# A change to a kernel

A Trainium2 kernel in raw Bass. Each change is traced through the code before it is run; then its result is given, and at the end why.

## The inputs

The reference program's inputs, by name, type and shape:

~~~text
x: float32 [128, 128, 128]
adj: float32 [128, 128, 128]
L0_gnn_W_q: float32 [128, 128]
L0_gnn_W_k: float32 [128, 128]
L0_gnn_W_v: float32 [128, 128]
L0_gnn_W_e: float32 [8, 1]
L0_gnn_W_o: float32 [128, 128]
L1_gnn_w_se: float32 [3, 128]
L1_gnn_b_se: float32 [3]
L1_gnn_conv1_w: float32 [128, 128, 1]
L1_gnn_bn1_g: float32 [128]
L1_gnn_bn1_b: float32 [128]
L1_gnn_bn1_m: float32 [128]
L1_gnn_bn1_v: float32 [128]
L1_gnn_conv2_w: float32 [128, 128, 17]
L1_gnn_bn2_g: float32 [128]
L1_gnn_bn2_b: float32 [128]
L1_gnn_bn2_m: float32 [128]
L1_gnn_bn2_v: float32 [128]
L1_gnn_w_msg: float32 [128, 128]
L1_gnn_b_msg: float32 [128]
L1_gnn_w_ih: float32 [384, 256]
L1_gnn_b_ih: float32 [384]
L1_gnn_w_hh: float32 [384, 128]
L1_gnn_b_hh: float32 [384]
L2_gnn_W_w: float32 [128, 128]
L2_gnn_W_b: float32 [128]
L2_gnn_a_w: float32 [256]
L2_gnn_a_b: float32 [1]
L3_gnn_W: float32 [128, 128]
L3_gnn_a: float32 [4, 64]
~~~

## The kernel

This version passes the check below. Parts that the changes do not touch are left out, as marked.

~~~python
from contextlib import ExitStack
import concourse.bass as bass
from concourse import mybir
F32 = mybir.dt.float32
BF16 = mybir.dt.bfloat16
ALU = mybir.AluOpType
ACT = mybir.ActivationFunctionType
AX = mybir.AxisListType.X
N = 128
GB = 4
W = GB * N
GROUPS = N // GB
H0, D0 = 8, 16
H3, D3 = 4, 32
# ... lines 15 to 25 left out
DMA = 16
(C_G1, C_B1, C_M1, C_V1, C_G2, C_B2, C_M2, C_V2, C_BIR, C_BIZ, C_BIN, C_BHR, C_BHZ, C_BHN, C_A1, C_A2,
 C_WB) = range(17)
NCOL = 17
R_WE, R_BM, R_WB, R_AB = 0, H0, H0 + N, H0 + 2 * N
NROW = H0 + 2 * N + 1
WQ, WK, WV, WO, W1, WM, WL2, WL2N, WL3, WL3T, WHH = (N * i for i in range(11))
WIC, WIN, WC2 = N * 13, N * 16, N * 19
NMAT = N * (19 + TAPS)
def build(nc, x_n, x_t, adj_n, adj_t, mats, wse, cols, rows, bse, att3, out):
    with ExitStack() as ctx:
        def sb(name, shape, dt=F32):
            return ctx.enter_context(nc.sbuf_tensor(name, shape, dt))
# ... lines 39 to 43 left out
        col = sb("col", [128, NCOL])
# ... lines 45 to 49 left out
        identb = sb("identb", [128, 128], BF16)
# ... lines 51 to 59 left out
        gb = sb("gb", [128, 2])
# ... lines 61 to 65 left out
        wa2b = sb("wa2b", [128, H3, 128])
        we = rowb[:, 0:H0]
        bmsg = rowb[:, H0:H0 + N]
        bl2 = rowb[:, H0 + N:H0 + 2 * N + 2]
        xn = [sb(f"xn{p}", [128, W]) for p in range(2)]
        xt = [sb(f"xt{p}", [128, W]) for p in range(2)]
# ... lines 72 to 77 stand in the diff
        kh = sb("kh", [128, H0, W])
        vpad = sb("vpad", [128, GB * H0 * 32])
# ... lines 80 to 89 left out
        x1T = sb("x1T", [128, W])
# ... lines 91 to 105 left out
        xcT = sb("xcT", [128, W])
        nmT = sb("nmT", [128, W])
        tr = sb("tr", [128, W])
        tz = sb("tz", [128, W])
        rr = sb("rr", [128, W])
        g1 = sb("g1", [128, W])
        g2 = sb("g2", [128, W])
# ... lines 113 to 121 left out
        hg = sb("hg", [128, GB, HC])
        dn = sb("dn", [128, GB])
# ... lines 124 to 130 stand in the diff
        l3 = sb("l3", [128, 2, W])
        nm3 = sb("nm3", [128, 2, GB])
# ... lines 133 to 137 left out
        o3T = sb("o3T", [128, W])
        r3 = sb("r3", [128, W])
        xo = [sb(f"xo{p}", [128, W]) for p in range(2)]
# ... lines 141 to 144 left out
        S = [ps("S0", [128, W]), ps("S1", [128, W])]
        T = ps("T", [128, W])
        O = ps("O", [128, W])
        M = ps("M", [128, 2, W])
# ... lines 149 to 155 stand in the diff
            x2t_ps x2T_ready h2_ps hb_done eg_ready hg_done num_ps dn_done rdn_done wr_done r2_done
            x3t_ps x3T_ready h3_ps h3_ready o3T_ready o3n_ps r3_done""".split()
        per_head = """kh_ready qk_ps sc_ready nm_ready exp_done rec_done p_ready tr_ps pT_ready pv_ps
            e3_ps z3_ready l3_done nm3_ready exp3_done rec3_done p3_ready tr3_ps pT3_ready pv3_ps""".split()
# ... lines 160 to 162 left out
        stored = [sem("stored0"), sem("stored1")]
# ... lines 164 to 167 left out
        ln_out = [sem(f"ln_out{i}") for i in range(4)]
# ... lines 169 to 175 left out
            return s.unsqueeze(2).broadcast_to([128, GB, N])
        def wait(eng, s, value):
# ... lines 178 to 193 stand in the diff
            def load(t, p):
                for dst, src in ((xt, x_t), (an, adj_n), (xn, x_n)):
                    sp.dma_start(dst[p][:, :], src[:, bass.ds(t * W, W)]).then_inc(loaded[p], DMA)
            def load_t(t, p):
                sp.dma_start(at[p][:, :], adj_t[:, bass.ds(t * W, W)]).then_inc(loaded_t[p], DMA)
            def load_t_next(t, p):
                sp.wait_ge(q["num_ps"], t - 1)
                load_t(t, p)
            def load_next(t, p):
                sp.wait_ge(q["v_ps"], t + 1)
                sp.wait_ge(q["res0_done"], t + 1)
                sp.wait_ge(q["mask3_ready"], t + 1)
                load(t + 2, p)
            def store(t, p):
                sp.wait_ge(ln_out[3], t + 1)
                sp.dma_start(out[:, bass.ds(t * W, W)], xo[p][:, :]).then_inc(stored[p], DMA)
            sp.dma_start(wm[:, 0:WIC], mats[:, 0:WIC]).then_inc(q["wload"], DMA)
            load(0, 0)
            sp.dma_start(col[:, :], cols).then_inc(q["wcol"], DMA)
            sp.dma_start(row[:, :], rows).then_inc(q["wcol"], DMA)
            sp.dma_start(wse_s[:, :], wse).then_inc(q["wcol"], DMA)
            sp.dma_start(bse_s[:, :], bse).then_inc(q["wcol"], DMA)
            sp.wait_ge(q["pads_set"], 1)
            for h in range(H3):
                for j in range(2):
                    sp.dma_start(att[h * D3:(h + 1) * D3, j * H3 + h:j * H3 + h + 1],
                                 att3[h, j * D3:(j + 1) * D3].rearrange("(d o) -> d o", o=1))\
                        .then_inc(q["wcol"], DMA)
            sp.dma_start(wm[:, WIC:NMAT], mats[:, WIC:NMAT]).then_inc(q["wload"], DMA)
            load(1, 1)
            load_t(0, 0)
# ... lines 225 to 240 stand in the diff
        def _(pool):
            pool.memset(ones[:, :], 1.0).then_inc(q["ones_set"], 1)
# ... lines 243 to 253 left out
            pool.affine_select(out=headm[:, :], in_=headm[:, :], compare_op=ALU.is_ge, fill=0.0, base=0,
                               pattern=[[-D0, H0]], channel_multiplier=1).then_inc(q["id_set"], 1)
# ... lines 256 to 258 left out
            pool.affine_select(out=headm[:, :], in_=headm[:, :], compare_op=ALU.is_ge, fill=0.0, base=D0 - 1,
                               pattern=[[D0, H0]], channel_multiplier=-1).then_inc(q["const_set"], 1)
            pool.affine_select(out=sel[:, :], in_=sel[:, :], compare_op=ALU.is_ge, fill=0.0, base=NS - 1,
                               pattern=[[NS, 4]], channel_multiplier=-1).then_inc(q["const_set"], 1)
            pool.tensor_copy(identb[:, :], ident[:, :]).then_inc(q["const_set"], 1)
            pool.wait_ge(q["const_set"], 2)
            pool.tensor_scalar(sel2[:, :], sel[:, 0:1], 2.0, 1.0, ALU.mult, ALU.mult).then_inc(q["const_set"], 1)
            pool.wait_ge(q["wcol"], 12 * DMA)
# ... lines 267 to 272 left out
            def rsqrt(i, u):
                pool.wait_ge(ln_aggr[i], u + 1)
                pool.tensor_tensor(veps[i][:, :], meanv[i][:, :, 1], eps4[:, :], ALU.add)\
                    .then_inc(ln_veps[i], 1)
                pool.wait_ge(ln_veps[i], u + 1)
# ... lines 278 to 295 stand in the diff
                    e, o = xs[:, 6:8], xs[:, 4:6]
                    tt = pool.tensor_tensor
                    tt(xs[:, 0:2].rearrange("p y b i -> p (y b i)"), e.rearrange("p y b i -> p (y b i)"),
                       o.rearrange("p y b i -> p (y b i)"), ALU.subtract)
                    tt(xs[:, 2], e[:, 1], o[:, 0], ALU.subtract)
                    tt(xs[:, 3, :, 0:QP - 1], e[:, 0, :, 1:QP], o[:, 1, :, 0:QP - 1], ALU.subtract)\
                        .then_inc(q["x1_ready"], 1)
                    pool.wait_ge(q["x1_ready"], m + 1)
                    x2l = xs[:, 0:6].rearrange("p (k y) b i -> p k y b i", y=2)
# ... lines 305 to 311 stand in the diff
                    pool.wait_ge(q["em_ready"], m + 1)
                    wait(pool, q["nmp_ps"], m)
                    pool.tensor_tensor(aT[:, :], em[:, :], at[1 - p][:, :], ALU.mult).then_inc(q["aT_done"], 1)
                if l1:
                    pool.wait_ge(q["n_ready"], m + 1)
                    wait(pool, q["y_done"], m)
                    pool.tensor_tensor(dx[:, :], x1T[:, :], nT[:, :], ALU.subtract)
# ... lines 319 to 328 stand in the diff
            mm = nc.tensor.matmul
            pe.wait_ge(q["ones_set"], 1)
            pe.wait_ge(q["wcol"], 12 * DMA)
            pe.wait_ge(q["wload"], 2 * DMA)
            mm(M[:, 0, 0:NROW - 1], ones[0:1, :], row[:, 0:NROW - 1], start=True, stop=True)\
# ... lines 334 to 337 left out
            mm(S[0][:, 0:2 * H3], wm[:, WL3T:WL3T + N], att[:, :], start=True, stop=True).then_inc(q["wa_ps"], 1)
            pe.wait_ge(q["brow_set"], 1)
            mm(S[1][:, 0:2], ones[0:1, :], brow[:, :], start=True, stop=True).then_inc(q["bl2_ps"], 1)
            pe.wait_ge(q["prep"], 1)
            def transpose4(dst, src):
                for b in range(GB):
                    last = nc.tensor.transpose(g(dst, b), g(src, b), ident[:, :])
                return last
# ... lines 346 to 353 stand in the diff
                last.then_inc(q["v_ps"], 1)
            def scores(s, h):
                if h == 0:
                    pe.wait_ge(q["mask0_ready"], s + 1)
                    pe.wait_ge(q["qT_ready"], s + 1)
                pe.wait_ge(q["kh_ready"], 8 * s + h + 1)
                wait(pe, q["sc_ready"], 8 * s + h - 1)
                mm(S[h % 2][:, :], identb[:, :], mask0[:, :], start=True, stop=False, skip_group_check=True)
                for b in range(GB):
                    last = mm(g(S[h % 2], b), g(qT, b), g(kh[:, h, :], b), start=False, stop=True,
                              skip_group_check=True)
                last.then_inc(q["qk_ps"], 1)
            def probs_T(s, h):
                pe.wait_ge(q["p_ready"], 8 * s + h + 1)
                wait(pe, q["pT_ready"], 8 * s + h)
                if h == 0:
                    pe.wait_ge(q["v_ready"], s + 1)
                transpose4(T, p0[:, h % 2, :]).then_inc(q["tr_ps"], 1)
            def values(s, h):
                pe.wait_ge(q["pT_ready"], 8 * s + h + 1)
                if h == 0:
                    wait(pe, q["oT_ready"], s)
# ... lines 376 to 381 left out
            def project_out(s):
                pe.wait_ge(q["oT_ready"], s + 1)
                for b in range(GB):
                    last = mm(g(T, b), g(oT, b), wm[:, WO:WO + N], start=True, stop=True)
                last.then_inc(q["wo_ps"], 1)
# ... lines 387 to 393 left out
            def conv(m, i):
# ... lines 395 to 397 left out
                    products(2, xs[:, 5], ws[2] + [tap(16)], start=True)
                    products(3, xs[:, 5], ws[2] + [tap(16)])
# ... lines 400 to 420 stand in the diff
                    wait(pe, q["g2_done"], m)
                    transpose4(M[:, 0, :], x1).then_inc(q["x1t_ps"], 1)
                if i == 1:
                    pe.wait_ge(q["x1T_ready"], m + 1)
                    wait(pe, ln_out[1], m)
                    mm(M[:, 1, :], wm[:, W1:W1 + N], x1T[:, :], start=True, stop=True).then_inc(q["c1_ps"], 1)
                    mm(M[0:KS, 0, :], wse_s[:, :], x1T[:, :], start=True, stop=True).then_inc(q["d_ps"], 1)
# ... lines 428 to 432 left out
                if i == 3:
                    pe.wait_ge(q["lr_done"], m + 1)
                    pe.wait_ge(q["m1_done"], m + 1)
                    for b in range(GB):
                        last = mm(g(M[:, 0, :], b), g(ll, b), g(lr, b), start=True, stop=True)
                    last.then_inc(q["arg_ps"], 1)
                conv(m, i)
                if i == 6:
                    pe.wait_ge(q["aT_done"], m + 1)
                    pe.wait_ge(q["msg_ready"], m + 1)
# ... lines 443 to 466 stand in the diff
                    for b in range(GB):
                        c = (b % 2) * HC
                        last = mm(L[:, b // 2, c:c + HC], g(x2T, b), l2w[:, :], start=True, stop=True)
                    last.then_inc(q["h2_ps"], 1)
                if i == 3:
                    pe.wait_ge(q["hg_done"], u + 1)
                    for b in range(GB):
# ... lines 474 to 506 stand in the diff
                    for b in range(GB):
                        last = mm(L[32 * h:32 * h + 32, 1, b * N:(b + 1) * N], h3[:, b, h * D3:(h + 1) * D3],
                                  g(pT3[:, h % 2, :], b), start=(b == 0), stop=True, skip_group_check=True)
                    last.then_inc(q["pv3_ps"], 1)
            def layer3_out(u):
# ... lines 512 to 549 stand in the diff
                dst = vpad[:, :].rearrange("p (m e f d) -> p m e f d", e=2, f=2, d=D0)
                fn(dst[:, :, 0, 0, :], src[:, :, 0, :], ACT.Copy)
                fn(dst[:, :, 1, 1, :], src[:, :, 1, :], ACT.Copy).then_inc(q["v_ready"], 1)
            def exps(s, h):
                act.wait_ge(q["nm_ready"], 8 * s + h + 1)
                wait(act, q["p_ready"], 8 * s + h - 1)
                for b in range(GB):
                    last = fn(g(e0[:, h % 2, :], b), g(sc0[:, h % 2, :], b), ACT.Exp, bias=nm0[:, h % 2, b:b + 1],
                              accum_out=sum0[:, h % 2, b:b + 1])
                last.then_inc(q["exp_done"], 1)
            def probs_T(s, h):
                act.wait_ge(q["tr_ps"], 8 * s + h + 1)
                wait(act, q["pv_ps"], 8 * s + h - 1)
                fn(pT0[:, h % 2, :], T[:, :], ACT.Copy).then_inc(q["pT_ready"], 1)
            def layer1(m, i):
                if i == 0:
                    act.wait_ge(q["x1t_ps"], m + 1)
                    wait(act, q["y_done"], m)
                    fn(x1T[:, :], M[:, 0, :], ACT.Copy).then_inc(q["x1T_ready"], 1)
                if i == 1:
# ... lines 570 to 576 left out
                    fn(dd[:, :], M[0:KS, 0, :], ACT.Identity, bias=bse_s[:, :]).then_inc(q["dd_ready"], 1)
                if i == 2:
                    act.wait_ge(q["dd_ready"], m + 1)
                    fn(sql[:, :], dd[:, :], ACT.Square, scale=sel[:, 2:3], bias=sel[:, 1:2])
                    fn(sqr[:, :], dd[:, :], ACT.Square, scale=sel[:, 1:2], bias=sel[:, 2:3])\
# ... lines 582 to 584 left out
                    fn(msg[:, :], m1[:, :], ACT.Relu).then_inc(q["msg_ready"], 1)
                if i == 3:
# ... lines 587 to 610 stand in the diff
                    fn(x2T[:, :], L[:, 0, :], ACT.Copy).then_inc(q["x2T_ready"], 1)
                if i == 1:
# ... lines 613 to 634 stand in the diff
                    wait(act, q["l3_done"], H3 * u + h - 1)
                    for b in range(GB):
# ... lines 637 to 644 stand in the diff
                        last = fn(g(e3[:, h % 2, :], b), g(l3[:, h % 2, :], b), ACT.Exp,
# ... lines 646 to 674 stand in the diff
            v = nc.vector
            dve.wait_ge(q["bn2_"], 1)
            v.tensor_tensor(bns[:, 0:1], bns[:, 0:1], col[:, C_G1:C_G1 + 1], ALU.mult)
            v.tensor_tensor(bns[:, 1:2], bns[:, 1:2], col[:, C_G2:C_G2 + 1], ALU.mult).then_inc(q["bn3_"], 1)
            dve.wait_ge(q["bn3_"], 1)
            v.tensor_tensor(bnt[:, 0:1], bns[:, 0:1], col[:, C_M1:C_M1 + 1], ALU.mult)
            v.tensor_tensor(bnt[:, 1:2], bns[:, 1:2], col[:, C_M2:C_M2 + 1], ALU.mult).then_inc(q["bn3_"], 1)
# ... lines 682 to 691 left out
            v.tensor_copy(brow[:, :], M[0:1, 1, 0:2]).then_inc(q["bn4_"], 1)
            dve.wait_ge(q["bn4_"], 2)
            v.tensor_tensor(brow[:, 0:1], brow[:, 0:1], row[:, R_AB:R_AB + 1], ALU.add).then_inc(q["brow_set"], 1)
# ... lines 695 to 699 left out
            v.tensor_copy(wa2[:, :], S[0][:, H3:2 * H3]).then_inc(q["wa_set"], 1)
# ... lines 701 to 712 left out
            v.tensor_copy(rowb[:, H0 + 2 * N:H0 + 2 * N + 2], S[1][:, 0:2]).then_inc(q["prep"], 1)
            dve.wait_ge(q["prep"], 1)
            def layer_norm(i, u, src):
                for b in range(GB):
                    last = v.bn_stats(stats[i][:, b, :], g(src, b))
                last.then_inc(ln_stats[i], 1)
                dve.wait_ge(q["prep"], 1)
                dve.wait_ge(ln_stats[i], u + 1)
                for b in range(GB):
                    last = v.bn_aggr(meanv[i][:, b, :], stats[i][:, b, :])
                last.then_inc(ln_aggr[i], 1)
            def layer_norm_end(i, u, src, dst):
                dve.wait_ge(ln_rstd[i], u + 1)
                dve.wait_ge(ln_aggr[i], u + 1)
                for b in range(GB):
                    last = v.tensor_scalar(g(dst, b), g(src, b), meanv[i][:, b, 0:1], rstd[i][:, b:b + 1],
                                           ALU.subtract, ALU.mult)
                last.then_inc(ln_out[i], 1)
            def masks(s, p, k):
                dve.wait_ge(loaded[p], (k + 1) * 3 * DMA)
                wait(dve, q["qk_ps"], 8 * s)
# ... lines 734 to 742 stand in the diff
                v.scalar_tensor_tensor(out=sc0[:, h % 2, :], in0=an[p][:, :], scalar=we[:, h:h + 1],
                                       in1=S[h % 2][:, :], op0=ALU.mult, op1=ALU.add).then_inc(q["sc_ready"], 1)
                dve.wait_ge(q["sc_ready"], 8 * s + h + 1)
                v.tensor_reduce(nm0[:, h % 2, :], per(sc0[:, h % 2, :]), AX, ALU.max, negate=True)\
                    .then_inc(q["nm_ready"], 1)
            def norm(s, h):
                dve.wait_ge(q["exp_done"], 8 * s + h + 1)
                v.reciprocal(rec0[:, h % 2, :], sum0[:, h % 2, :]).then_inc(q["rec_done"], 1)
                dve.wait_ge(q["rec_done"], 8 * s + h + 1)
                wait(dve, q["tr_ps"], 8 * s + h - 1)
                v.tensor_tensor(per(p0[:, h % 2, :]), per(e0[:, h % 2, :]), wide(rec0[:, h % 2, :]), ALU.mult)\
                    .then_inc(q["p_ready"], 1)
            def front_end(s, p):
                dve.wait_ge(q["wo_ps"], s + 1)
                wait(dve, ln_out[0], s)
                v.tensor_tensor(r0[:, :], T[:, :], xn[p][:, :], ALU.add).then_inc(q["res0_done"], 1)
                dve.wait_ge(q["res0_done"], s + 1)
                layer_norm(0, s, r0)
            def layer1(m, i):
                if i == 2:
                    dve.wait_ge(q["msg_ps"], m + 1)
                    wait(dve, q["msg_ready"], m)
                    v.tensor_tensor(per(m1[:, :]), per(M[:, 0, :]),
                                    bmsg.unsqueeze(1).broadcast_to([128, GB, N]), ALU.add)\
# ... lines 767 to 770 left out
                    v.scalar_tensor_tensor(out=lr[:, :], in0=dd[:, :], scalar=sel[:, 0:1], in1=sqr[:, :],
# ... lines 772 to 778 stand in the diff
                        last = v.scalar_tensor_tensor(
                            out=phases(vT[:, :])[:, c], in0=phases(M[:, 1, :])[:, c // 2], scalar=bns[:, 1:2],
                            in1=phases(x1T[:, :])[:, c], op0=ALU.mult, op1=ALU.add)
                    last.then_inc(q["v1_done"], 1)
                    dve.wait_ge(q["v1_done"], m + 1)
                    for x in range(2):
                        half = vT[:, :].rearrange("p (b x n) -> p x b n", b=GB, x=2)[:, x]
                        last = v.scalar_tensor_tensor(
# ... lines 787 to 793 stand in the diff
                    v.scalar_tensor_tensor(out=u1[:, :], in0=M[:, 1, :], scalar=bns[:, 1:2], in1=vT[:, :],
                                           op0=ALU.mult, op1=ALU.add).then_inc(q["u_done"], 1)
                if i == 9:
                    dve.wait_ge(q["tr_ready"], m + 1)
                    v.tensor_scalar(rr[:, :], tr[:, :], 0.5, 0.5, ALU.mult, ALU.add).then_inc(q["rr_done"], 1)
# ... lines 799 to 810 stand in the diff
                    v.scalar_tensor_tensor(out=zd[:, :], in0=tz[:, :], scalar=1.0, in1=dx[:, :],
                                           op0=ALU.add, op1=ALU.mult).then_inc(q["zd_done"], 1)
                    dve.wait_ge(q["zd_done"], m + 1)
                    wait(dve, q["yt_ps"], m)
                    v.scalar_tensor_tensor(out=yT[:, :], in0=zd[:, :], scalar=0.5, in1=nx[:, :],
                                           op0=ALU.mult, op1=ALU.add).then_inc(q["y_done"], 1)
                if i == 12:
                    dve.wait_ge(q["yt_ps"], m + 1)
                    layer_norm(1, m, M[:, 1, :])
                if i == 13:
# ... lines 821 to 827 stand in the diff
                    for a in range(2):
                        last = v.tensor_tensor(h2[:, 2 * a:2 * a + 2, :],
                                               L[:, a, 0:2 * HC].rearrange("p (b c) -> p b c", c=HC),
                                               bl2.unsqueeze(1).broadcast_to([128, 2, HC]), ALU.add)
# ... lines 832 to 838 left out
                if i == 3:
# ... lines 840 to 849 left out
                    dve.wait_ge(ln_out[1], u + 1)
                    wait(dve, ln_out[2], u)
                    for b in range(GB):
                        last = v.scalar_tensor_tensor(out=g(r2, b), in0=num[:, b // 2, b % 2, 0:N],
                                                      scalar=wr[:, b:b + 1], in1=g(x2, b),
                                                      op0=ALU.mult, op1=ALU.add)
                    last.then_inc(q["r2_done"], 1)
# ... lines 857 to 875 stand in the diff
                                           in1=z3[:, h % 2, :], op0=ALU.mult, op1=ALU.max)\
                        .then_inc(q["l3_done"], 1)
# ... lines 878 to 897 stand in the diff
                        if i == H0 + 4:
# ... lines 899 to 914 stand in the diff
    import numpy as np
# ... lines 916 to 949 left out
~~~

## The check

Each version is built for the chip and then run in the instruction-level simulator with its race detector on. The run must end, and the outputs must be finite and agree with the reference within bounds. A version can fail by a data race, a semaphore race, a deadlock, NaN or inf, wrong values, a read of memory that it has not written, or a refusal by the build. The simulator fills memory that was never written with NaN and refuses most reads of bytes that still belong to an earlier tile.

## Change 1, to the kernel above

~~~diff
--- before.py
+++ after.py
@@ -72,6 +72,7 @@
         an = [sb(f"an{p}", [128, W]) for p in range(2)]
         at = [sb(f"at{p}", [128, W]) for p in range(2)]
         mask3 = [sb(f"mask3{p}", [128, W], BF16) for p in range(2)]
+        mask3_late = sb("mask3_late", [128, W], BF16)
         mask0 = sb("mask0", [128, W], BF16)
         qT = sb("qT", [128, W])
         kT = sb("kT", [128, W])
@@ -124,7 +125,7 @@
         rdn = sb("rdn", [128, GB])
         wr = sb("wr", [128, GB])
         r2 = sb("r2", [128, W])
-        x3 = sb("x3", [128, W])
+        x3 = [sb(f"x3{p}", [128, W]) for p in range(2)]
         x3T = sb("x3T", [128, W])
         h3 = sb("h3", [128, GB, GC])
         z3 = sb("z3", [128, 2, W])
@@ -149,7 +150,7 @@
         L = ps("L", [128, 2, W])
         names = """wload wcol ones_set pads_set sel_set id_set const_set bn1_ bn2_ bn3_ bn4_ rows_ps rowb_set
             brow_ps brow_set bl2_ps bl2_set wa_ps wa_set wa2b_set prep
-            q_ps k_ps v_ps qT_ready kT_ready v_ready mask0_ready mask3_ready oT_ready wo_ps res0_done
+            q_ps k_ps v_ps qT_ready kT_ready v_ready mask0_ready mask3_ready mask3_kept oT_ready wo_ps res0_done
             x1t_ps x1T_ready c1_ps hp_ready x1_ready x2_ready wsum_set cp_ps v1_done v2_done d_ps dd_ready sq_ready lr_done msg_ps m1_done msg_ready c2_ps
             u_done xc_ready arg_ps em_ready aT_done nmp_ps nmT_ready ghn_ps r_ps tr_ready z_ps tz_ready
             gin_ps rr_done g1_done g2_done n_ready dx_done zd_done y_done yt_ps
@@ -178,16 +179,16 @@
             if isinstance(value, int) and value <= 0:
                 return
             eng.wait_ge(s, value)
+        def phases_of(t):
+            return [not isinstance(t, int) or 0 <= t - d < GROUPS for d in (0, 1, 2, 3, 4, -1)]
         def steps(eng, step):
-            step(0, 0, True, False, False)
-            step(0, 1, True, True, False)
-            step(1, 0, True, True, True)
-            step(1, 1, True, True, True)
-            with eng.Fori(2, GROUPS // 2) as k:
-                step(k, 0, True, True, True)
-                step(k, 1, True, True, True)
-            step(GROUPS // 2, 0, False, True, True)
-            step(GROUPS // 2, 1, False, False, True)
+            for t in range(6):
+                step(t // 2, t % 2, phases_of(t))
+            with eng.Fori(3, GROUPS // 2 - 1) as k:
+                step(k, 0, [True] * 6)
+                step(k, 1, [True] * 6)
+            for t in range(GROUPS - 2, GROUPS + 4):
+                step(t // 2, t % 2, phases_of(t))
         block = ctx.enter_context(nc.Block())
         @block.sync
         def _(sp):
@@ -225,16 +226,20 @@
             load_t(1, 1)
             load_next(0, 0)
             load_next(1, 1)
-            with sp.Fori(1, GROUPS // 2 - 1) as k:
+            for t in (2, 3):
+                load_t_next(t, t % 2)
+                load_next(t, t % 2)
+            store(0, 0)
+            with sp.Fori(2, GROUPS // 2 - 1) as k:
                 for p in range(2):
                     load_t_next(2 * k + p, p)
                     load_next(2 * k + p, p)
-                    store(2 * k + p - 2, p)
+                    store(2 * k + p - 3, 1 - p)
             for t in (GROUPS - 2, GROUPS - 1):
                 load_t_next(t, t % 2)
-                store(t - 2, t % 2)
-            store(GROUPS - 2, 0)
-            store(GROUPS - 1, 1)
+                store(t - 3, 1 - t % 2)
+            for t in range(GROUPS - 3, GROUPS):
+                store(t, t % 2)
             sp.wait_ge(stored[0], DMA * GROUPS // 2)
             sp.wait_ge(stored[1], DMA * GROUPS // 2)
         @block.gpsimd
@@ -278,18 +283,20 @@
                 pool.tensor_tensor(rstd[i][:, :], veps[i][:, :], neghalf[:, :], ALU.pow)\
                     .then_inc(ln_rstd[i], 1)
             def k_heads(s):
-                wait(pool, q["wo_ps"], s)
+                wait(pool, q["qk_ps"], 8 * s)
                 pool.wait_ge(q["kT_ready"], s + 1)
                 pool.tensor_tensor(kh[:, 0, :], kT[:, :], headm[:, 0:1].broadcast_to([128, W]), ALU.mult)\
                     .then_inc(q["kh_ready"], 1)
-                for h in range(1, H0):
+            def k_heads_rest(s, heads):
+                for h in heads:
                     pool.tensor_scalar(kh[:, h, :], kT[:, :], headm[:, h:h + 1], 1.0, ALU.mult, ALU.mult)\
                         .then_inc(q["kh_ready"], 1)
-            def step(k, p, l0, l1, l23):
+            def step(k, p, phases_now):
+                l0, l1, l2, l3, l3e, ahead = phases_now
                 t = 2 * k + p
                 m, u = t - 1, t - 2
-                if l0:
-                    k_heads(t)
+                if l3e:
+                    rsqrt(3, t - 4)
                 if l1:
                     pool.wait_ge(q["hp_ready"], m + 1)
                     wait(pool, q["c2_ps"], m)
@@ -305,7 +312,7 @@
                     tt(xd[:, :, :, :], x2l[:, :, 0], x2l[:, :, 1], ALU.subtract)
                     tt(xf[:, :, :, 0:QP - 1], x2l[:, :, 0, :, 1:QP], x2l[:, :, 1, :, 0:QP - 1], ALU.subtract)\
                         .then_inc(q["x2_ready"], 1)
-                if l23:
+                if l2:
                     rsqrt(2, u)
                 if l1:
                     pool.wait_ge(loaded_t[1 - p], (k + p) * DMA)
@@ -319,10 +326,15 @@
                     pool.tensor_tensor(nx[:, :], x1T[:, :], nT[:, :], ALU.add).then_inc(q["dx_done"], 1)
                 if l0:
                     rsqrt(0, t)
+                if ahead:
+                    k_heads(t + 1)
+                    k_heads_rest(t + 1, range(1, 4))
                 if l1:
                     rsqrt(1, m)
-                if l23:
-                    rsqrt(3, u)
+                if ahead:
+                    k_heads_rest(t + 1, range(4, H0))
+            k_heads(0)
+            k_heads_rest(0, range(1, H0))
             steps(pool, step)
         @block.tensor
         def _(pe):
@@ -346,8 +358,10 @@
             def project(s, p, k):
                 pe.wait_ge(loaded[p], (k + 1) * 3 * DMA)
                 wait(pe, q["sc_ready"], 8 * s)
+                wait(pe, q["pT3_ready"], H3 * (s - 3))
                 mm(S[0][:, :], wm[:, WQ:WQ + N], xt[p][:, :], start=True, stop=True).then_inc(q["q_ps"], 1)
                 mm(S[1][:, :], wm[:, WK:WK + N], xt[p][:, :], start=True, stop=True).then_inc(q["k_ps"], 1)
+            def project_v(s, p):
                 wait(pe, q["res0_done"], s)
                 for b in range(GB):
                     last = mm(g(T, b), g(xt[p], b), wm[:, WV:WV + N], start=True, stop=True)
@@ -400,21 +414,23 @@
                 if i == 3:
                     pe.wait_ge(q["x2_ready"], m + 1)
                     products(0, xs[:, 3], ws[4])
+                if i == 4:
                     products(1, xs[:, 1], ws[3] + [tap(16)])
                     products(2, xd[:, 2], ws[0] + [tap(16)])
                     products(3, xf[:, 2], ws[1]).then_inc(q["cp_ps"], 1)
-                if i == 4:
+                if i == 5:
                     pe.wait_ge(q["v2_done"], m + 1)
                     products(0, xd[:, 1], [tap(4 * c + 1) for c in range(4)], start=True)
                     products(1, xf[:, 1], [tap(4 * c + 3) for c in range(4)])
-                if i == 5:
+                if i == 6:
                     products(2, xd[:, 0], [tap(4 * c) for c in range(5)])
                     products(3, xf[:, 0], [tap(4 * c + 2) for c in range(4)]).then_inc(q["c2_ps"], 1)
-            def gate(bank, j, parts, done):
+            def gate(bank, j, parts, done, first=True):
                 for n, (w, src) in enumerate(parts):
                     last = mm(M[:, bank, :], wm[:, w + j * N:w + (j + 1) * N], src[:, :],
-                              start=(n == 0), stop=(n == len(parts) - 1))
-                last.then_inc(q[done], 1)
+                              start=(first and n == 0), stop=(done is not None and n == len(parts) - 1))
+                if done is not None:
+                    last.then_inc(q[done], 1)
             def layer1(m, i):
                 if i == 0:
                     pe.wait_ge(ln_out[0], m + 1)
@@ -443,24 +459,25 @@
                     for b in range(GB):
                         last = mm(g(M[:, 0, :], b), g(msg, b), g(aT, b), start=True, stop=True)
                     last.then_inc(q["nmp_ps"], 1)
+                if i == 7:
+                    pe.wait_ge(q["nmT_ready"], m + 1)
+                    gate(0, 0, [(WHH, x1T), (WIN, nmT)], None)
                 if i == 8:
-                    pe.wait_ge(q["nmT_ready"], m + 1)
                     pe.wait_ge(q["xc_ready"], m + 1)
-                    gate(1, 0, [(WHH, x1T), (WIC, xcT), (WIN, nmT)], "r_ps")
-                    gate(0, 1, [(WHH, x1T), (WIC, xcT), (WIN, nmT)], "z_ps")
+                    gate(0, 0, [(WIC, xcT)], "r_ps", first=False)
+                    gate(1, 1, [(WHH, x1T), (WIN, nmT), (WIC, xcT)], "z_ps")
                 if i == 9:
                     pe.wait_ge(q["tr_ready"], m + 1)
-                    gate(1, 2, [(WHH, x1T)], "ghn_ps")
+                    gate(0, 2, [(WHH, x1T)], "ghn_ps")
                     pe.wait_ge(q["tz_ready"], m + 1)
-                    gate(0, 2, [(WIC, xcT), (WIN, nmT)], "gin_ps")
+                    gate(1, 2, [(WIC, xcT), (WIN, nmT)], "gin_ps")
                 if i == 12:
                     pe.wait_ge(q["y_done"], m + 1)
                     transpose4(M[:, 1, :], yT).then_inc(q["yt_ps"], 1)
-            def layers23(t, i, p, l0):
-                u = t - 2
+            def layer2(u, i, p):
                 if i == 0:
                     pe.wait_ge(ln_out[1], u + 1)
-                    wait(pe, q["r3_done"], u)
+                    wait(pe, q["r3_done"], u - 1)
                     transpose4(L[:, 0, :], x2).then_inc(q["x2t_ps"], 1)
                 if i == 1:
                     pe.wait_ge(q["x2T_ready"], u + 1)
@@ -474,33 +491,38 @@
                         c = (b % 2) * HC
                         last = mm(L[:, b // 2, c:c + HC], g(at[p], b), hg[:, b, :], start=True, stop=True)
                     last.then_inc(q["num_ps"], 1)
+            def layer3(t, u, i, p, l0, l2):
+                if i == 4:
+                    pe.wait_ge(ln_out[2], u + 1)
+                    if l2:
+                        pe.wait_ge(q["r2_done"], u + 2)
+                    else:
+                        pe.wait_ge(q["r3_done"], u)
+                    transpose4(L[:, 0, :], x3[p]).then_inc(q["x3t_ps"], 1)
                 if i == 5:
-                    pe.wait_ge(ln_out[2], u + 1)
-                    transpose4(L[:, 0, :], x3).then_inc(q["x3t_ps"], 1)
-                if i == 6:
                     pe.wait_ge(q["x3T_ready"], u + 1)
                     for b in range(GB):
                         c = (b % 2) * GC
                         last = mm(L[:, b // 2, c:c + GC], g(x3T, b), l3w[:, :], start=True, stop=True)
                     last.then_inc(q["h3_ps"], 1)
-                if 9 <= i < 9 + H3:
-                    h = i - 9
+                if 6 <= i < 6 + H3:
+                    h = i - 6
+                    if h == 0:
+                        pe.wait_ge(q["h3_ready"], u + 1)
+                        pe.wait_ge(q["mask3_kept"], u + 1)
+                    else:
+                        pe.wait_ge(q["z3_ready"], H3 * u + h)
+                    mm(L[:, 0, :], wa2b[:, h, :], x3T[:, :], start=True, stop=False)
+                    mm(L[:, 0, :], identb[:, :], mask3_late[:, :], start=False, stop=True)\
+                        .then_inc(q["e3_ps"], 1)
+                if 8 <= i < 8 + H3:
+                    h = i - 8
                     pe.wait_ge(q["p3_ready"], H3 * u + h + 1)
                     if l0 and h == 0:
                         pe.wait_ge(q["sc_ready"], H0 * t + H0)
                     if h >= 2:
                         pe.wait_ge(q["pT3_ready"], H3 * u + h - 1)
                     transpose4(S[h % 2], p3[:, h % 2, :]).then_inc(q["tr3_ps"], 1)
-                if 7 <= i < 7 + H3:
-                    h = i - 7
-                    if h == 0:
-                        pe.wait_ge(q["h3_ready"], u + 1)
-                        pe.wait_ge(q["mask3_ready"], u + 1)
-                    else:
-                        pe.wait_ge(q["z3_ready"], H3 * u + h)
-                    mm(L[:, 0, :], wa2b[:, h, :], x3T[:, :], start=True, stop=False)
-                    mm(L[:, 0, :], identb[:, :], mask3[p][:, :], start=False, stop=True)\
-                        .then_inc(q["e3_ps"], 1)
                 if 9 <= i < 9 + H3:
                     h = i - 9
                     pe.wait_ge(q["pT3_ready"], H3 * u + h + 1)
@@ -512,38 +534,47 @@
                 pe.wait_ge(q["o3T_ready"], u + 1)
                 pe.wait_ge(q["z3_ready"], H3 * u + H3)
                 transpose4(L[:, 0, :], o3T).then_inc(q["o3n_ps"], 1)
-            def step(k, p, l0, l1, l23):
+            def step(k, p, phases_now):
+                l0, l1, l2, l3, l3e, ahead = phases_now
                 t = 2 * k + p
                 for i in range(SLOTS):
                     if l0:
-                        if i == 0:
-                            project(t, p, k)
-                        if 0 <= i - 1 < H0:
-                            scores(t, i - 1)
-                        if 0 <= i - 3 < H0:
-                            probs_T(t, i - 3)
+                        if 0 <= i < H0:
+                            scores(t, i)
+                        if 0 <= i - 2 < H0:
+                            probs_T(t, i - 2)
                     if l1:
                         layer1(t - 1, i)
-                    if l23:
-                        layers23(t, i, p, l0)
                     if l0:
                         if 0 <= i - 3 < H0:
                             values(t, i - 3)
                         if i == H0 + 3:
                             project_out(t)
-                    if l23 and i == SLOTS - 1:
-                        layer3_out(t - 2)
+                    if l2:
+                        layer2(t - 2, i, p)
+                    if l3:
+                        layer3(t, t - 3, i, 1 - p, l0, l2)
+                        if i == SLOTS - 1:
+                            layer3_out(t - 3)
+                    if ahead:
+                        if i == SLOTS - 2:
+                            project(t + 1, 1 - p, k + p)
+                        if i == SLOTS - 1:
+                            project_v(t + 1, 1 - p)
+            project(0, 0, 0)
+            project_v(0, 0)
             steps(pe, step)
         @block.scalar
         def _(act):
             fn = nc.scalar.activation
-            def project(s, p, k):
+            def project(s):
                 act.wait_ge(q["q_ps"], s + 1)
                 wait(act, q["qk_ps"], 8 * s)
                 fn(qT[:, :], S[0][:, :], ACT.Copy, scale=float(D0) ** -0.5).then_inc(q["qT_ready"], 1)
                 act.wait_ge(q["k_ps"], s + 1)
                 wait(act, q["kh_ready"], 8 * s)
                 fn(kT[:, :], S[1][:, :], ACT.Copy).then_inc(q["kT_ready"], 1)
+            def project_v(s):
                 act.wait_ge(q["v_ps"], s + 1)
                 wait(act, q["pv_ps"], 8 * s)
                 src = T[:, :].rearrange("p (m e d) -> p m e d", e=2, d=D0)
@@ -587,24 +618,25 @@
                     act.wait_ge(q["arg_ps"], m + 1)
                     wait(act, q["aT_done"], m)
                     fn(em[:, :], M[:, 0, :], ACT.Exp).then_inc(q["em_ready"], 1)
-                if i == 7:
+                if i == 6:
                     act.wait_ge(q["nmp_ps"], m + 1)
                     wait(act, q["gin_ps"], m)
                     fn(nmT[:, :], M[:, 0, :], ACT.Copy).then_inc(q["nmT_ready"], 1)
+                if i == 7:
                     act.wait_ge(q["u_done"], m + 1)
                     fn(xcT[:, :], u1[:, :], ACT.Relu, bias=bnb[:, 1:2]).then_inc(q["xc_ready"], 1)
                 if i == 8:
                     act.wait_ge(q["r_ps"], m + 1)
                     wait(act, q["rr_done"], m)
-                    fn(tr[:, :], M[:, 1, :], ACT.Tanh, bias=gb[:, 0:1], scale=0.5).then_inc(q["tr_ready"], 1)
+                    fn(tr[:, :], M[:, 0, :], ACT.Tanh, bias=gb[:, 0:1], scale=0.5).then_inc(q["tr_ready"], 1)
                     act.wait_ge(q["z_ps"], m + 1)
                     wait(act, q["zd_done"], m)
-                    fn(tz[:, :], M[:, 0, :], ACT.Tanh, bias=gb[:, 1:2], scale=0.5).then_inc(q["tz_ready"], 1)
+                    fn(tz[:, :], M[:, 1, :], ACT.Tanh, bias=gb[:, 1:2], scale=0.5).then_inc(q["tz_ready"], 1)
                 if i == 10:
                     act.wait_ge(q["g2_done"], m + 1)
                     wait(act, q["dx_done"], m)
                     fn(nT[:, :], g2[:, :], ACT.Tanh, bias=col[:, C_BIN:C_BIN + 1]).then_inc(q["n_ready"], 1)
-            def layers23(u, i):
+            def layer2(u, i):
                 if i == 0:
                     act.wait_ge(q["x2t_ps"], u + 1)
                     wait(act, q["h2_ps"], u)
@@ -613,22 +645,23 @@
                     act.wait_ge(q["hb_done"], u + 1)
                     wait(act, q["wr_done"], u)
                     fn(eg[:, :, :], h2[:, :, N:HC], ACT.Exp).then_inc(q["eg_ready"], 1)
-                if i == 5:
+            def layer3(u, i):
+                if i == 4:
                     act.wait_ge(q["x3t_ps"], u + 1)
                     wait(act, q["e3_ps"], H3 * u)
                     fn(x3T[:, :], L[:, 0, :], ACT.Copy).then_inc(q["x3T_ready"], 1)
-                if i == 6:
+                if i == 5:
                     act.wait_ge(q["h3_ps"], u + 1)
                     wait(act, q["pv3_ps"], H3 * u)
                     fn(h3[:, :, :].rearrange("p (a b) c -> p a (b c)", a=2), L[:, 0:2, 0:2 * GC], ACT.Copy)\
                         .then_inc(q["h3_ready"], 1)
-                if 9 <= i < 9 + H3:
-                    h = i - 9
+                if 8 <= i < 8 + H3:
+                    h = i - 8
                     act.wait_ge(q["tr3_ps"], H3 * u + h + 1)
                     wait(act, q["pv3_ps"], H3 * u + h - 1)
                     fn(pT3[:, h % 2, :], S[h % 2][:, :], ACT.Copy).then_inc(q["pT3_ready"], 1)
-                if 7 <= i < 7 + H3:
-                    h = i - 7
+                if 6 <= i < 6 + H3:
+                    h = i - 6
                     if h == 0:
                         act.wait_ge(q["h3_ready"], u + 1)
                     act.wait_ge(q["e3_ps"], H3 * u + h + 1)
@@ -637,8 +670,8 @@
                         last = fn(g(z3[:, h % 2, :], b), g(L[:, 0, :], b), ACT.Identity,
                                   bias=h3[:, b, N + h:N + h + 1])
                     last.then_inc(q["z3_ready"], 1)
-                if 8 <= i < 8 + H3:
-                    h = i - 8
+                if 7 <= i < 7 + H3:
+                    h = i - 7
                     act.wait_ge(q["nm3_ready"], H3 * u + h + 1)
                     wait(act, q["p3_ready"], H3 * u + h - 1)
                     for b in range(GB):
@@ -646,29 +679,36 @@
                                   bias=nm3[:, h % 2, b:b + 1], accum_out=sum3[:, h % 2, b:b + 1])
                     last.then_inc(q["exp3_done"], 1)
             act.wait_ge(q["prep"], 1)
-            def step(k, p, l0, l1, l23):
+            def step(k, p, phases_now):
+                l0, l1, l2, l3, l3e, ahead = phases_now
                 t = 2 * k + p
                 for i in range(SLOTS):
                     if l0:
-                        if i == 0:
-                            project(t, p, k)
+                        if 0 <= i - 1 < H0:
+                            exps(t, i - 1)
                         if 0 <= i - 2 < H0:
-                            exps(t, i - 2)
-                        if 0 <= i - 3 < H0:
-                            probs_T(t, i - 3)
+                            probs_T(t, i - 2)
                         if i == H0 + 3:
                             act.wait_ge(q["pv_ps"], 8 * t + 8)
                             wait(act, q["wo_ps"], t)
                             fn(oT[:, :], O[:, :], ACT.Copy).then_inc(q["oT_ready"], 1)
                     if l1:
                         layer1(t - 1, i)
-                    if l23:
-                        layers23(t - 2, i)
-                    if l23 and i == SLOTS - 1:
-                        u = t - 2
-                        act.wait_ge(q["pv3_ps"], H3 * u + H3)
-                        wait(act, q["o3n_ps"], u)
-                        fn(o3T[:, :], L[:, 1, :], ACT.Copy).then_inc(q["o3T_ready"], 1)
+                    if l2:
+                        layer2(t - 2, i)
+                    if l3:
+                        layer3(t - 3, i)
+                        if i == SLOTS - 2:
+                            act.wait_ge(q["pv3_ps"], H3 * (t - 3) + H3)
+                            wait(act, q["o3n_ps"], t - 3)
+                            fn(o3T[:, :], L[:, 1, :], ACT.Copy).then_inc(q["o3T_ready"], 1)
+                    if ahead:
+                        if i == SLOTS - 2:
+                            project(t + 1)
+                        if i == SLOTS - 1:
+                            project_v(t + 1)
+            project(0)
+            project_v(0)
             steps(act, step)
         @block.vector
         def _(dve):
@@ -734,9 +774,13 @@
                 v.tensor_scalar(mask0[:, :], an[p][:, :], 0.0, NEG0, ALU.is_equal, ALU.mult)\
                     .then_inc(q["mask0_ready"], 1)
             def masks3(s, p):
-                wait(dve, q["e3_ps"], H3 * (s - 1))
+                wait(dve, q["mask3_kept"], s - 1)
                 v.tensor_scalar(mask3[p][:, :], an[p][:, :], 0.0, NEG3, ALU.is_le, ALU.mult)\
                     .then_inc(q["mask3_ready"], 1)
+            def keep_mask3(u, p):
+                dve.wait_ge(q["mask3_ready"], u + 1)
+                wait(dve, q["e3_ps"], H3 * u)
+                v.tensor_copy(mask3_late[:, :], mask3[p][:, :]).then_inc(q["mask3_kept"], 1)
             def scores(s, h, p):
                 dve.wait_ge(q["qk_ps"], 8 * s + h + 1)
                 wait(dve, q["exp_done"], 8 * s + h - 1)
@@ -772,7 +816,7 @@
                                            op0=ALU.mult, op1=ALU.subtract)
                     v.scalar_tensor_tensor(out=ll[:, :], in0=dd[:, :], scalar=sel2[:, 0:1], in1=sql[:, :],
                                            op0=ALU.mult, op1=ALU.add).then_inc(q["lr_done"], 1)
-                if i == 3:
+                if i == 4:
                     dve.wait_ge(q["cp_ps"], m + 1)
                     dve.wait_ge(q["x1T_ready"], m + 1)
                     for c in range(4):
@@ -787,7 +831,7 @@
                             out=half, in0=M[:, 1, :].rearrange("p (b x n) -> p x b n", b=GB, x=2)[:, 1],
                             scalar=bns[:, 1:2], in1=half, op0=ALU.mult, op1=ALU.add)
                     last.then_inc(q["v2_done"], 1)
-                if i == 6:
+                if i == 7:
                     dve.wait_ge(q["c2_ps"], m + 1)
                     dve.wait_ge(q["v2_done"], m + 1)
                     wait(dve, q["xc_ready"], m)
@@ -799,12 +843,12 @@
                 if i == 10:
                     dve.wait_ge(q["rr_done"], m + 1)
                     dve.wait_ge(q["ghn_ps"], m + 1)
-                    v.scalar_tensor_tensor(out=g1[:, :], in0=M[:, 1, :], scalar=col[:, C_BHN:C_BHN + 1],
+                    v.scalar_tensor_tensor(out=g1[:, :], in0=M[:, 0, :], scalar=col[:, C_BHN:C_BHN + 1],
                                            in1=rr[:, :], op0=ALU.add, op1=ALU.mult).then_inc(q["g1_done"], 1)
                     dve.wait_ge(q["g1_done"], m + 1)
                     dve.wait_ge(q["gin_ps"], m + 1)
                     wait(dve, q["n_ready"], m)
-                    v.tensor_tensor(g2[:, :], M[:, 0, :], g1[:, :], ALU.add).then_inc(q["g2_done"], 1)
+                    v.tensor_tensor(g2[:, :], M[:, 1, :], g1[:, :], ALU.add).then_inc(q["g2_done"], 1)
                 if i == 11:
                     dve.wait_ge(q["dx_done"], m + 1)
                     dve.wait_ge(q["tz_ready"], m + 1)
@@ -821,7 +865,7 @@
                     wait(dve, q["x2t_ps"], m)
                     wait(dve, q["r2_done"], m)
                     layer_norm_end(1, m, M[:, 1, :], x2)
-            def layers23(u, i):
+            def layer2(u, i, p):
                 if i == 1:
                     dve.wait_ge(q["h2_ps"], u + 1)
                     wait(dve, q["hg_done"], u)
@@ -857,19 +901,20 @@
                     dve.wait_ge(q["r2_done"], u + 1)
                     layer_norm(2, u, r2)
                 if i == 4:
-                    wait(dve, q["x3t_ps"], u)
-                    wait(dve, q["r3_done"], u)
-                    layer_norm_end(2, u, r2, x3)
-                if 8 <= i < 8 + H3:
-                    h = i - 8
+                    wait(dve, q["x3t_ps"], u - 1)
+                    wait(dve, q["r3_done"], u - 1)
+                    layer_norm_end(2, u, r2, x3[p])
+            def layer3(u, i):
+                if 7 <= i < 7 + H3:
+                    h = i - 7
                     dve.wait_ge(q["exp3_done"], H3 * u + h + 1)
                     v.reciprocal(rec3[:, h % 2, :], sum3[:, h % 2, :]).then_inc(q["rec3_done"], 1)
                     dve.wait_ge(q["rec3_done"], H3 * u + h + 1)
                     wait(dve, q["tr3_ps"], H3 * u + h - 1)
                     v.tensor_tensor(per(p3[:, h % 2, :]), per(e3[:, h % 2, :]), wide(rec3[:, h % 2, :]),
                                     ALU.mult).then_inc(q["p3_ready"], 1)
-                if 7 <= i < 7 + H3:
-                    h = i - 7
+                if 6 <= i < 6 + H3:
+                    h = i - 6
                     dve.wait_ge(q["z3_ready"], H3 * u + h + 1)
                     wait(dve, q["exp3_done"], H3 * u + h - 1)
                     v.scalar_tensor_tensor(out=l3[:, h % 2, :], in0=z3[:, h % 2, :], scalar=SLOPE,
@@ -878,20 +923,36 @@
                     dve.wait_ge(q["l3_done"], H3 * u + h + 1)
                     v.tensor_reduce(nm3[:, h % 2, :], per(l3[:, h % 2, :]), AX, ALU.max, negate=True)\
                         .then_inc(q["nm3_ready"], 1)
-            def step(k, p, l0, l1, l23):
+            def layer3_end(u, p, k):
+                dve.wait_ge(q["o3n_ps"], u + 1)
+                dve.wait_ge(ln_out[2], u + 1)
+                wait(dve, ln_out[3], u)
+                v.tensor_tensor(r3[:, :], L[:, 0, :], x3[p][:, :], ALU.add).then_inc(q["r3_done"], 1)
+                dve.wait_ge(q["r3_done"], u + 1)
+                layer_norm(3, u, r3)
+            def step(k, p, phases_now):
+                l0, l1, l2, l3, l3e, ahead = phases_now
                 t = 2 * k + p
                 for i in range(SLOTS):
                     if l0:
+                        if 0 <= i < H0:
+                            scores(t, i, p)
+                        if 0 <= i - 1 < H0:
+                            norm(t, i - 1)
+                    if l3e:
                         if i == 0:
-                            masks(t, p, k)
-                        if 0 <= i - 1 < H0:
-                            scores(t, i - 1, p)
-                        if 0 <= i - 2 < H0:
-                            norm(t, i - 2)
+                            layer3_end(t - 4, p, k)
+                        if i == 1:
+                            wait(dve, stored[p], (k - 2) * DMA)
+                            layer_norm_end(3, t - 4, r3, xo[p])
                     if l1:
                         layer1(t - 1, i)
-                    if l23:
-                        layers23(t - 2, i)
+                    if l2:
+                        layer2(t - 2, i, p)
+                    if l3:
+                        layer3(t - 3, i)
+                    if ahead and i == H0 + 2:
+                        masks(t + 1, 1 - p, k + p)
                     if l0:
                         if i == H0 + 3:
                             front_end(t, p)
@@ -899,16 +960,9 @@
                             wait(dve, q["x1t_ps"], t)
                             layer_norm_end(0, t, r0, x1)
                             masks3(t, p)
-                    if l23 and i == SLOTS - 1:
-                        u = t - 2
-                        dve.wait_ge(q["o3n_ps"], u + 1)
-                        dve.wait_ge(ln_out[2], u + 1)
-                        wait(dve, ln_out[3], u)
-                        v.tensor_tensor(r3[:, :], L[:, 0, :], x3[:, :], ALU.add).then_inc(q["r3_done"], 1)
-                        dve.wait_ge(q["r3_done"], u + 1)
-                        layer_norm(3, u, r3)
-                        wait(dve, stored[p], (k - 1) * DMA)
-                        layer_norm_end(3, u, r3, xo[p])
+                    if l2 and i == H0 + 3:
+                        keep_mask3(t - 2, p)
+            masks(0, 0, 0)
             steps(dve, step)
 SLOTS = 14
 def kernel(**inputs):
~~~

### Trace

1. Hunks in order.
   - Buffers: new `mask3_late` (bf16) and a pair `x3[p]`; new semaphore `mask3_kept`.
   - `steps`: six flags from `phases_of`, t=0..5 unrolled, Fori over k=3..14, then t=30..35 (GROUPS=32).
   - SP: stores lag three groups.
   - Pool: `rsqrt(3,t-4)` moves first; `k_heads(t+1)` runs ahead.
   - PE: `project`/`project_v` for t+1 in slots 12/13; conv slots shift; gate banks of M swap and the r gate splits over slots 7 and 8; layers 2 and 3 separate, with layer 3 on t-3 in slots 4..13.
   - Act: matching slots, o3T in slot 12.
   - DVE: `masks(t+1)` in slot 10, `keep_mask3(t-2)` in slot 11, `layer3_end(t-4)` in slots 0 and 1.

2. Loop coverage. t=0: flags d=0 and d=-1 only. t=3 first has layer 3 (u=0), t=4 first has l3e. Fori covers t=6..29; t+1≤30, so all six flags are true. t=30: ahead gives group 31; t=31: ahead is false. t=34: l3 (u=31) and l3e (30); t=35: l3e for 31. Each phase runs 32 times; group 0's projection and masks are issued before `steps`.

3. SP. Startup loads 0 and 1, then `load_next(0..3)` bring 2..5, then `store(0,0)`. k=2: t=4 stores group 1 into parity 1; t=5 stores group 2. At t=29, group 26 is stored; the tail stores 27, 28, then 29..31. Can a store block a load that its own producer needs? DVE slot 10 of step t needs group t+1, loaded by `load_next(t-1)`. Before it on SP is `store(t-5)`, whose `ln_out[3]` comes in step t-1 slot 1. `load_next(t-1)` needs `res0_done` and `mask3_ready` of step t-1. No cycle. `stored[p] >= (k-2)*DMA`: at t=6, k=3, one store (group 0) must be done before `xo[0]` takes group 2. That matches.

4. Loaded counts. `project(t+1, 1-p, k+p)` waits (k+p+1)·48. t=0: loaded[1]≥48. t=1: loaded[0]≥96, group 2. Correct. `load_next` reloads xt only after `v_ps >= t+1`, and an after `mask3_ready`, which DVE reaches behind scores and masks of that group.

5. S banks. PE slot 12 waits `sc_ready >= 8(t+1)` and `pT3_ready >= 4(t-2)`. Layer 3 of u=t-3 makes exactly 4(t-2), its last in Act slot 11. So S0 and S1 have been read. Next, `scores(t+1,0)` overwrites S0 after `qT_ready`, and S1 only after `kh_ready`, which follows `kT_ready`. Layer 3's transposes into S wait `sc_ready` 8t+8. With l0 false, earlier pT3 waits on PE itself cover S.

6. T, qT, kT, kh, mask0. `project_v(t+1)` waits `res0_done >= t+1`, the read of T by `front_end(t)`; `probs_T` at h=0 waits `v_ready`. qT waits `qk_ps` 8(t+1), kT waits `kh_ready` 8(t+1), `k_heads` waits `qk_ps` 8(t+1), and mask0 waits the same `qk_ps`. The dropped `wo_ps` wait guarded kh; `qk_ps` counts its last reader directly.

7. Pool order: does `k_heads(t+1)` before `rsqrt(1,m)` lock up? It waits kT from Act slot 12, which waits PE slot 12. PE slot 12 needs `y_done` (DVE slot 11, after Pool's dx), pT3 from Act slot 11 and `sc_ready`. DVE stops for `ln_rstd[1]` only in slot 13, and PE slot 12 needs nothing from there. `rsqrt(0,t)` stays ahead of it, so DVE slot 12 proceeds. No cycle. `rsqrt(3,t-4)` first needs DVE slot 0, which needs `o3n_ps` of the preceding step.

8. M banks. Slot 6: conv finishes in bank 1 (`c2_ps`), nmp in bank 0. Act slot 6 copies bank 0 to nmT; slot 7 waits `nmT_ready` and opens bank 0 with WHH `start=True`, then WIN. Is anything else written to bank 0 before WIC? Printed slots 7 and 8 show only the `first=False` WIC matmul, so it adds, as the Trainium skill's PSUM page says for written bits. Bank 1's z gate starts after `xc_ready`, behind `u_done`, the read of bank 1. ghn into bank 0 waits `tr_ready`; gin into bank 1 waits `tz_ready`. DVE reads match: g1 from bank 0, g2 from bank 1. The next `transpose4(M[:,0])` waits `g2_done`, after `g1_done`; yT into bank 1 waits `y_done`, downstream of g2.

9. nmT and xcT are last read by gin; Act waits `gin_ps` m at slot 6, ahead of both writes on its queue. Conv slots: `cp_ps` at PE 4, DVE v1/v2 at 4, PE 5 waits `v2_done`, `c2_ps` at PE 6, u1 at DVE 7. Forward only.

10. L banks. Step t slot 0: layer 2 waits `r3_done >= t-3`, so r3 of group t-4, read in DVE slot 0, is done; o3T's read of bank 1 precedes `o3n_ps`. Num occupies L until r2; layer 3 slot 4 waits `r2_done >= t-1`, which is group t-2. At t=34, without layer 2, `r3_done >= 31` covers group 30. h3 waits `x3T_ready`; e3 waits `h3_ready`; pv3 uses bank 1 after h3 was copied. `layer3_out` waits `z3_ready` and `o3T_ready` before bank 0.

11. Layer 3 slot order: e3(h) slot 6+h, z3 and l3 the same, exp3 and p3 slot 7+h, tr3 slot 8+h, pv3 slot 9+h. e3 waits z3(h-1) from the preceding slot; tr3 waits p3 from the preceding slot. Act in slot i puts pT3, z3, exp3 in that order, and PE in slot i gives e3 then tr3 without needing that slot's Act results. No loop.

12. x3 pair. Group t-2 writes `x3[p]` at slot 4 after `x3t_ps >= t-3` and `r3_done >= t-3`: the former holder, t-4, is finished. Layer 3 of t-3 passes `1-p`, the right parity; `layer3_end(t-4)` takes `x3[p]`.

13. mask3. `keep_mask3(t-2,p)` waits `mask3_ready` for same-engine visibility and `e3_ps` 4(t-2), meaning group t-3 has consumed `mask3_late`. `masks3(t)` overwrites `mask3[p]` after `mask3_kept >= t-1`, made one slot before. PE's e3 for t-3 waits `mask3_kept >= t-2`, from step t-1. The last keep is t=33 for group 31, used at t=34. The copy is SBUF bf16 of equal shape on VectorE, legal.

14. LN 3: r3 waits `ln_out[3] >= u`; stats are per index. Space grows by 3 KiB per partition; the total cannot be formed from the printed lines. The conv start and hp waits are left out, and their slots are not moved here.

15. Forecast: no fault found. The riskiest new access is `mask3_late`, overwritten while PE may still read it; `wait(dve, q["e3_ps"], H3 * u)` closes that, with `mask3_kept` on PE the other way. Remaining risk lies in unseen lines. A pass is expected.

Verdict before the run: it passes the check (chance of passing: 88 in 100).

### Result

The version passed the check.

## Why change 1 passed

A near version failed with a data race:

~~~text
PsumBankConflict: PSUM bank conflict (core 0): DVE READ(L) and the earlier PE WRITE(L) both use PSUM bank 6, partitions 0-31, and nothing orders them: the earlier instruction is PE instruction #8085 and engine DVE is only synchronized with PE instructions through #8081.
Prior Instruction I-4134 :  PE Matmult out=[dt.float32@L_set+384:[[1024, 128], [1, 128]]] in=[dt.float32@ident_set:[[128, 128], [1, 128]], dt.float32@x31_set+384:[[512, 128], [1, 128]]] start_tensor_calc=True stop_tensor_calc=True is_transpose=True tile_size=(128, 128) tile_position=(0, 0)  update:S[x3t_ps]++1
[cut]
~~~

From that version to this one:

~~~diff
--- before.py
+++ after.py
@@ -497,4 +497,6 @@
                     if l2:
                         pe.wait_ge(q["r2_done"], u + 2)
+                    else:
+                        pe.wait_ge(q["r3_done"], u)
                     transpose4(L[:, 0, :], x3[p]).then_inc(q["x3t_ps"], 1)
                 if i == 5:
~~~

The weak place is the drain step t=34. Group 30's residual is added there by DVE in slot 0, `v.tensor_tensor(r3[:, :], L[:, 0, :], x3[p][:, :], ALU.add)`, while PE's only layer-3 group, 31, soon writes the same bank with `transpose4(L[:, 0, :], x3[p])`.

In steps 4 to 33 layer 2 also runs on PE, and its `wait(pe, q["r3_done"], u - 1)` holds PE until that read is over. At t=34, t-2 is 32, so `l2` is false and both that wait and `r2_done` disappear. `ln_out[2] >= 32` does not help: DVE finished it in step 33, before the read. The added `else` branch, `pe.wait_ge(q["r3_done"], u)` with u=31, requires the reads of groups 0 to 30 to have completed.

The near version lacks only that branch. Its message names a DVE read of L, bank 6, against a transpose of `x31_set+384` that updates `x3t_ps`: the parity-1 x3, last block. That fits group 31 at t=34. DVE's sync through PE #8081 is likely the `o3n_ps` transpose, four matmuls before #8085.

The rule, from the message and the Trainium skill's PSUM page, is that two engines touching one bank and quadrant must be ordered.

On a chip. No chip run of this version is shown, and a pass in the simulator leaves that open.

The trace in hindsight. The forecast was right. Step 10 decided it: "At t=34, without layer 2, `r3_done >= 31` covers group 30" is the line whose absence fails in the near version. Its count holds: `r3_done >= 31` means groups 0 to 30. The closing step called `mask3_late` the riskiest access, while the near run shows the L bank at t=34 was the place a missing wait is reported. Step 14 left the conv start and hp waits and the space total unseen; the pass settles those for the build and simulator only.

To carry over. When a pipeline stage is split and its phases are switched by flags, check each drain step for waits that sat in a phase now off: a PSUM bank reused there still needs the previous reader's completion, even if steady state got it from the other phase.
